# A change to a kernel

A Trainium2 kernel in raw Bass. Each change is traced through the code before it is run; then its result is given, and at the end why.

## The inputs

From the reference program:

~~~python
kernel_name = 'mk_lm_tower_d2_tok_ids512_r4_522131'
~~~

The reference program's inputs, by name, type and shape:

~~~text
x: int32 [64, 256]
L0_tok_weight: float32 [8000, 128]
L0_attn_Wqkv: float32 [384, 128]
L0_attn_temperature: float32 [8, 1, 1]
L0_attn_Wproj: float32 [128, 128]
L0_attn_bproj: float32 [128]
L0_ffn_W_router: float32 [128, 32]
L0_ffn_b_router: float32 [32]
L0_ffn_W_up: float32 [8, 128, 341]
L0_ffn_b_up: float32 [8, 341]
L0_ffn_W_down: float32 [32, 341, 128]
L0_ffn_b_down: float32 [32, 128]
L1_attn_Wq: float32 [128, 1024]
L1_attn_Wk: float32 [128, 1024]
L1_attn_Wv: float32 [128, 1024]
L1_attn_Wo: float32 [1024, 128]
L1_attn_bo: float32 [128]
L1_ffn_gate_w: float32 [128, 8]
L1_ffn_gate_b: float32 [8]
L1_ffn_w1: float32 [8, 128, 256]
L1_ffn_b1: float32 [8, 256]
L1_ffn_w2: float32 [8, 256, 128]
L1_ffn_b2: float32 [8, 128]
~~~

## The kernel

This version passes the check below. Parts that the changes do not touch are left out, as marked.

~~~python
from contextlib import ExitStack
import concourse.bass as bass
from concourse import mybir
F32 = mybir.dt.float32
F16 = mybir.dt.float16
F32R = mybir.dt.float32r
BF16 = mybir.dt.bfloat16
U32 = mybir.dt.uint32
U16 = mybir.dt.uint16
I32 = mybir.dt.int32
ALU = mybir.AluOpType
ACT = mybir.ActivationFunctionType
AX = mybir.AxisListType
P = 128
C = 128
NTOK = 64 * 256
NT = NTOK // P
TG = 4
NG = NT // TG
# ... lines 20 to 22 left out
CAP = NTOK // E0
FF = 341
FCH = (128, 128, FF - 256)
ROW = C + E0
H1 = 8
# ... lines 28 to 34 stand in the diff
AREAS = [E1 * (r + UT) for r in REGS]
BASES = [sum(AREAS[:k]) for k in range(NK)]
NUNS = [2 * TG * (g1 - g0) + E1 for g0, g1 in PORTS]
# ... lines 38 to 59 stand in the diff
    def __init__(self, eng, sem, base=0):
        self.eng, self.sem, self.base, self.n = eng, sem, base, 0
    def done(self, ins):
# ... lines 63 to 66 left out
def lm_tower(nc, x, L0_tok_weight, L0_attn_Wqkv, L0_attn_temperature, L0_attn_Wproj, L0_attn_bproj,
# ... lines 68 to 70 left out
    with ExitStack() as ctx:
        def sb(name, shape, dt=F32):
            return ctx.enter_context(nc.sbuf_tensor(name, shape, dt))
        def sem(name):
            return ctx.enter_context(nc.semaphore(name))
        bank = [ctx.enter_context(nc.psum_tensor(f"bank{n}", [P, 512], F32)) for n in range(8)]
        hbuf = nc.dram_tensor("hbuf", (NTOK, C), F32).ap()
        xrow = nc.dram_tensor("xrow", (NTOK, ROW), F32).ap()
        h3buf = nc.dram_tensor("h3buf", (NTOK, C), F32).ap()
# ... lines 80 to 82 left out
        spread_rows = nc.dram_tensor("spread_rows", (sum(AREAS), XW), F32).ap()
        bundle = nc.dram_tensor("bundle", (E1, P, WB), F32).ap()
# ... lines 85 to 141 left out
        before = sb("before", [P, P])
# ... lines 143 to 235 left out
        ends = sb("ends", [1, NK, E1], U32)
        ui = sb("ui", [P, NK], I32)
        uf = sb("uf", [P, NK])
        row0f = sb("row0f", [P, NK, E1])
# ... lines 240 to 245 left out
        unit_x = sb("unit_x", [P, NK], U32)
        unit_r = sb("unit_r", [P, NK], U32)
        pcf = pc[:].rearrange("p e t -> p (e t)")
        b2s = pcf[:, 3072:4096].rearrange("p (x c) -> p x c", x=E1)
        xu = kb[:, 2592:2592 + XR * XW].rearrange("p (u c) -> p u c", u=XR)
# ... lines 251 to 254 left out
        yw = pcf[:, 1024:1280].rearrange("p (u c) -> p u c", u=2)
        yu = pcf[:, 1280:1792].rearrange("p (u c) -> p u c", u=YR)
        vof = vo_place[:].rearrange("p k n -> p (k n)")
# ... lines 258 to 266 stand in the diff
        res = pcf[:, 3072:4096].rearrange("p (q j c) -> p q j c", q=2, j=TG)
        with ExitStack() as early:
            def sbe(name, shape):
                return early.enter_context(nc.sbuf_tensor(name, shape, F32))
# ... lines 271 to 359 left out
        g_ready = sem("g_ready")
        vo_mm = sem("vo_mm")
        vo_ready = sem("vo_ready")
        s_mm = sem("s_mm")
        max_ready = sem("max_ready")
        exp_ready = sem("exp_ready")
# ... lines 366 to 368 left out
        prT_ready = sem("prT_ready")
        head_mm = sem("head_mm")
        h3_ready = sem("h3_ready")
        h3_out = [sem(f"h3_out{p}") for p in range(2)]
        NB = NTOK // (2 * P)
        GBANK, VBANK, SBANK, TBANK, OBANK = 0, 2, (3, 4), 5, 1
        S_LAG, N_LAG, T_LAG, O_LAG = 1, 2, 4, 5
        PRN = 5
        def there(u, count=NB * H1):
            return not isinstance(u, int) or 0 <= u < count
# ... lines 379 to 385 left out
        lg4_ready = sem("lg4_ready")
# ... lines 387 to 390 left out
        rank_read = sem("rank_read")
# ... lines 392 to 396 left out
        table_ready = sem("table_ready")
        xu_in = [sem(f"xu_in{q}") for q in range(WR)]
# ... lines 399 to 405 stand in the diff
        yw_ready = sem("yw_ready")
        upu_mm = sem("upu_mm")
        hTu_ready = sem("hTu_ready")
        yu_ready = sem("yu_ready")
        z_out = [sem(f"z_out{q}") for q in range(YR)]
        z_in = [sem(f"z_in{p}") for p in range(2)]
        res_step = sem("res_step")
        res_ready = sem("res_ready")
# ... lines 414 to 426 stand in the diff
            return bank[7] if c < INSIDE else bank[(7, 5)[(c - INSIDE) % 2]]
        def free_at(c):
            return c if c <= INSIDE else c - 1
# ... lines 430 to 434 left out
        DTOK = NG * P - ATOK
        PIECES = ((0, 640), (640, 2048), (2048, DTOK))
# ... lines 437 to 447 stand in the diff
            for v in range(1, NP // 2 - 1):
                for w in range(2):
# ... lines 450 to 456 left out
        def _(sp):
# ... lines 458 to 473 left out
            def store_rows(g, p):
                sp.wait_ge(p_ready, g + 1)
                sp.dma_start(xrow_g[bass.ds(g, 1)].rearrange("a p j c -> (a p) j c"), xr[:, p]).then_inc(stored_x[p], 16)
            def one(v, w):
# ... lines 478 to 481 left out
                for p in range(2):
                    g = 2 * i + p
                    sp.wait_ge(h1_ready, g + 1)
                    sp.dma_start(hbuf_g[bass.ds(g, 1)].rearrange("a p j c -> (a p) j c"), h1[:, p]).then_inc(stored[p], 16)
# ... lines 486 to 491 left out
            def load_up(u, p):
                sp.dma_start(wup[:, p], L0_ffn_W_up[bass.ds(u, 1)].rearrange("a h f -> (a h) f")).then_inc(wup_in[p], 16)
            def load_down(e, p):
# ... lines 495 to 497 left out
                sp.dma_start(wdn[FCH[2]:FCH[2] + 1, p, 2], L0_ffn_b_down[bass.ds(e, 1)]).then_inc(wdn_in[p], 16)
# ... lines 499 to 510 left out
            def load_h2(n, p):
                sp.dma_start(hx[:, p], hbuf_b[bass.ds(n, 1)].rearrange("a p j c -> (a p) j c")).then_inc(h2_in[p], 16)
# ... lines 513 to 519 left out
            sp.wait_ge(consts4, 10 + 3 * NK)
# ... lines 521 to 523 left out
            def make_bundle():
                sp.wait_ge(w_c, 16 * (12 + NK))
                sp.wait_ge(b1_ready, 1)
                place = bundle.rearrange("x p c -> p x c")
# ... lines 528 to 531 left out
            def pad_regions(k):
                g1 = PORTS[k][1]
                sp.wait_ge(table_step, PER_TABLE * k + 1)
                for e in range(E1):
                    end = sp.value_load(ends[0:1, k, e:e + 1], min_val=0, max_val=BASES[k] + E1 * REGS[k] - UT)
                    sp.dma_start(spread_rows[bass.ds(end, UT)], padrow[:]).then_inc(padded, 16)
                sp.wait_ge(bundled, 64)
                sp.wait_ge(padded, 16 * E1 * (k + 1))
                sp.wait_ge(spread, 128 * g1)
                sp.wait_ge(table_ready, k + 1)
            def load_unit(t):
                k = portion_of(t)
                j = t - UNIT0[k]
                if t >= WR:
                    sp.wait_ge(yu_ready, t - WR + 1)
                if t >= XR:
                    sp.wait_ge(z_out[(t - XR) % YR], given(t - XR + 1, (t - XR) % YR))
                r = sp.value_load(unit_r[j:j + 1, k:k + 1], min_val=0, max_val=BASES[k] + AREAS[k] - UT)
                sp.dma_start(xu_at(t), spread_rows[bass.ds(r, UT)]).then_inc(xu_in[t % WR], 16)
# ... lines 551 to 564 stand in the diff
                    sp.dma_start(out_g[bass.ds(c - 2, 1)].rearrange("a p j c -> (a p) j c"), res[:, c % 2]).then_inc(out_done[c % 2], 16)
                if c < NG:
                    k = portion(c)
                    if c == PORTS[k][0]:
                        for q in range(YR):
                            sp.wait_ge(z_out[q], given(UNIT0[k + 1], q))
                        for q in range(2):
                            sp.wait_ge(h3_out[q], 16 * PORTS[k][1])
                    sp.dma_start(zx[:, c % 2], zbuf_g[bass.ds(c, 1)].rearrange("a p j c -> (a p) j c")).then_inc(z_in[c % 2], 16)
                    sp.dma_start(h3x[:, c % 2], h3buf_g[bass.ds(c, 1)].rearrange("a p j c -> (a p) j c")).then_inc(z_in[c % 2], 16)
# ... lines 575 to 610 stand in the diff
                sp.wait_ge(out_done[p], 16 * (NG // 2))
        @block.gpsimd
        def _(pool):
# ... lines 614 to 646 left out
            for k in range(NK):
                pool.iota(row0[:, k], pattern=[[REGS[k], E1]], base=BASES[k], channel_multiplier=0).then_inc(consts4, 1)
                pool.iota(ui[:, k:k + 1], pattern=[[0, 1]], base=BASES[k], channel_multiplier=UT).then_inc(consts4, 1)
            pool.wait_ge(consts4, 4 + 2 * NK)
# ... lines 651 to 660 left out
            pool.wait_ge(consts4, 12 + 3 * NK)
# ... lines 662 to 665 left out
            def gather(g, w, p):
                q = 2 * w + p
                pool.tensor_copy(idst[:, q], ids[:, bass.ds(TG * g, TG)]).then_inc(idst_ready, 1)
# ... lines 669 to 740 left out
            def double(g):
                xr4 = xr4s[g % 2]
                pool.wait_ge(xn4_ready, g + 1)
                pool.nop(nofuse=True)
                pool.tensor_copy(xr4[:, 1, :, 0:C], xr4[:, 0, :, 0:C]).then_inc(twice, 1)
            def scatter(g, k, j):
                if k == 0 and j == 0:
                    pool.wait_ge(twice, g + 1)
                    pool.wait_ge(pos_ready, g + 1)
                pool.nop(nofuse=True)
                pool.indirect_dma_start(out=spread_rows, out_offset=bass.IndirectOffsetOnAxis(ap=pos[:, k, j:j + 1], axis=0),
                                        in_=xr4s[g % 2][:, k, j], in_offset=None).then_inc(spread, 16)
            def residual(n):
                i, p = n // 2, n % 2
                pool.wait_ge(h2_in[p], 16 * (i + 1))
                if n >= 2:
                    pool.wait_ge(h3_ready, n - 1)
                pool.tensor_tensor(hb[:, p], hx[:, p], bo[:].unsqueeze(1).to_broadcast([P, 2, C]), ALU.add)\
                    .then_inc(hb_ready, 1)
            def give_unit(t):
                pool.wait_ge(yu_ready, t + 1)
                pool.nop(nofuse=True)
                pool.indirect_dma_start(out=zbuf, out_offset=bass.IndirectOffsetOnAxis(
                    ap=xu_at(t)[:, C + 1:XW].bitcast(U32), axis=0), in_=yu[:, t % YR], in_offset=None,
                    bounds_check=2 * NTOK - 1, oob_is_err=False).then_inc(z_out[t % YR], 16)
            def add_rows(c):
                pool.wait_ge(z_in[c % 2], 32 * (c // 2 + 1))
                if c >= 2:
                    pool.wait_ge(out_done[c % 2], 16 * (c // 2))
                pool.tensor_tensor(res[:, c % 2], zx[:, c % 2, :, 0:C], zx[:, c % 2, :, C:2 * C], ALU.add).then_inc(res_step, 1)
# ... lines 771 to 801 stand in the diff
        def _(act):
            act.wait_ge(consts, 7)
# ... lines 804 to 828 left out
            def probs_turned(g, p):
                act.wait_ge(pT_mm, g + 1)
                act.activation(kb[:, bass.ds(g * P, P)], bank[4 * p + 3][:, 0:P], ACT.Copy).then_inc(pT_ready, 1)
            def one(v, w):
                i = 2 * v + w
                g0, r0 = 2 * i, 2 * (i - 1)
                for p in range(2):
                    act.wait_ge(xT_mm, g0 + p + 1)
                    act.activation(xT[:, p], bank[4 * p][:, :], ACT.Copy).then_inc(xT_ready, 1)
                for p in range(2):
                    for m in range(2):
                        b2 = bank[4 * p + 1 + m][:, :].rearrange("p (j n) -> p j n", j=2)
                        act.wait_ge(kv_mm, 2 * (g0 + p) + m + 1)
# ... lines 842 to 846 left out
                for p in range(2):
                    act.wait_ge(q_mm, g0 + p + 1)
# ... lines 849 to 858 left out
                for p in range(2):
                    act.wait_ge(oT_mm, g0 + p + 1)
# ... lines 861 to 929 left out
            def exps(u, h):
                act.wait_ge(max_ready, u + 1)
                if u >= PRN:
                    act.wait_ge(prT_mm, u - PRN + 1)
                s2 = bank[SBANK[h % 2]]
                act.activation(pr[:, u % PRN, 0:P], s2[:, 0:P], ACT.Exp, bias=nmax[:, h % 4, 0:1],
                               accum_out=rsum[:, h % 4, 0:1])
                act.activation(pr[:, u % PRN, P:3 * P], s2[:, P:3 * P], ACT.Exp, bias=nmax[:, h % 4, 1:2],
                               accum_out=rsum[:, h % 4, 1:2]).then_inc(exp_ready, 1)
                if u + 2 < NB * H1:
                    set_mask(u + 2)
            def set_mask(u):
                if u >= 2:
                    act.wait_ge(exp_ready, u - 1)
# ... lines 944 to 951 left out
            def gates_turned(g):
                act.wait_ge(xT4_mm, g + 1)
                act.activation(xT4, bank[GBANK][:, :], ACT.Copy).then_inc(xT4_ready, 1)
            def gaps(g):
                act.wait_ge(gap_ready, g + 1)
                act.activation(tw[:, 1], gap[:], ACT.Exp).then_inc(gap_exp, 1)
            def unit_step(c):
                x, up, down = STEPS[c]
                act.wait_ge(xy_mm, c + 1)
                if x is not None:
                    act.activation(xTu[:, x % 2], xy_bank(c)[:, 0:P], ACT.Copy).then_inc(xTu_ready, 1)
                if down is not None:
                    if down >= 2:
                        act.wait_ge(yu_ready, down - 1)
                    act.activation(yw[:, down % 2], xy_bank(c)[:, P:2 * P], ACT.Copy, scale=xu_at(down)[:, C:C + 1])\
                        .then_inc(yw_ready, 1)
                if up is not None:
                    act.wait_ge(upu_mm, up + 1)
                    for k in range(2):
# ... lines 971 to 1023 stand in the diff
            dve.tensor_copy(idrowf[:], idrow[:]).then_inc(prep_c, 1)
            dve.wait_ge(consts, 7)
# ... lines 1026 to 1034 left out
            ROOT = 13
            def inv_sqrt(k, steps, v, y, t, h):
# ... lines 1037 to 1040 left out
                elif k == 1:
                    ins = dve.tensor_scalar(t.bitcast(U32), h.bitcast(U32), 1, None, ALU.logical_shift_right)
                elif k == 2:
                    ins = dve.tensor_scalar(y.bitcast(I32), t.bitcast(I32), -1.0, float(0x5F3759DF), ALU.mult, ALU.add)
                elif k == 3:
# ... lines 1046 to 1094 left out
            def one(v, w):
                i = 2 * v + w
                steps = Steps(dve, dve_step, BEFORE + sum(round_steps(j) for j in range(i)))
                g0, r0 = 2 * i, 2 * (i - 1)
# ... lines 1099 to 1109 left out
                for p in range(2):
                    ob = [bank[4 * p + 2 * m][:, 0:2 * (C + H0)] for m in range(2)]
                    for m in range(2):
                        dve.wait_ge(o_mm, 2 * (g0 + p) + m + 1)
                        last = dve.tensor_scalar(den[:, p, 2 * m:2 * m + 2], ob[m].rearrange("p (j n) -> p j n", j=2)[:, :, C:C + H0],
# ... lines 1115 to 1119 left out
                    for m in range(2):
                        for j in range(2):
                            o5 = ob[m][:, j * (C + H0):j * (C + H0) + C].rearrange("p (h d) -> p h d", h=H0)
                            last = dve.tensor_tensor(oo[:, p, 2 * m + j].rearrange("p (h d) -> p h d", h=H0), o5,
# ... lines 1124 to 1313 left out
                n_ = prep_now["steps"] = Steps(dve, prep_step, PREP * n)
# ... lines 1315 to 1333 left out
            def maxima(u, h):
                dve.wait_ge(s_mm, u + 1)
                s2 = bank[SBANK[h % 2]]
                dve.tensor_reduce(nmax[:, h % 4, 0:1], s2[:, 0:P], AX.X, ALU.max, negate=True)
                dve.tensor_reduce(nmax[:, h % 4, 1:2], s2[:, P:3 * P], AX.X, ALU.max, negate=True).then_inc(max_ready, 1)
            def inverses(u, h):
                dve.wait_ge(exp_ready, u + 1)
                dve.reciprocal(rinv[:, h % 4], rsum[:, h % 4]).then_inc(rinv_ready, 1)
            def norm_first(u, h):
                dve.wait_ge(rinv_ready, u + 1)
                dve.tensor_scalar(pr[:, u % PRN, 0:P], pr[:, u % PRN, 0:P], rinv[:, h % 4, 0:1], None, ALU.mult)
            def norm_rest(u, h):
                dve.tensor_scalar(pr[:, u % PRN, P:3 * P], pr[:, u % PRN, P:3 * P], rinv[:, h % 4, 1:2], None, ALU.mult)\
                    .then_inc(pr_ready, 1)
            def turn(u, h):
                dve.wait_ge(prT_mm, u + 1)
                if not isinstance(u, int) or u >= 2:
                    dve.wait_ge(head_mm, u - 1)
                dve.tensor_copy(prT[:, h % 2], bank[TBANK][:, 0:3 * P]).then_inc(prT_ready, 1)
# ... lines 1353 to 1355 left out
            def gate_stats(g):
# ... lines 1357 to 1367 left out
            def gate_root(k):
                if k < ROOT:
                    inv_sqrt(k, gate_steps["now"], mv4[:, :, 1], r4[:, 0], r4[:, 1], r4[:, 2])
            def gate_norm(g):
                gate_steps["now"].wait()
                hh = h3[:].rearrange("p q j c -> p (q j) c")
                if g >= 2:
                    dve.wait_ge(spread, 128 * (g - 1))
                for j in range(TG):
                    ins = dve.tensor_scalar(xr4s[g % 2][:, 0, j, 0:C], hh[:, j], mv4[:, j, 0:1], r4[:, 0, j:j + 1], ALU.subtract, ALU.mult)
                ins.then_inc(xn4_ready, 1)
            def gate_logits(g):
                dve.wait_ge(gate_mm, g + 1)
                dve.tensor_tensor(lg4[:], bank[GBANK][:, 0:TG * E1].rearrange("p (j x) -> p j x", j=TG),
                                  gb[:].unsqueeze(1).to_broadcast([P, TG, E1]), ALU.add).then_inc(lg4_ready, 1)
            def gate_top(g):
# ... lines 1384 to 1395 left out
            def gate_mask(g):
# ... lines 1397 to 1406 left out
            def gate_weights(g):
# ... lines 1408 to 1419 left out
            def gate_place(g):
# ... lines 1421 to 1432 left out
                dve.wait_ge(rank_read, g + 1)
# ... lines 1434 to 1448 left out
            def finish(n, q, i, p):
                dve.wait_ge(head_mm, H1 * n + H1)
                dve.wait_ge(hb_ready, n + 1)
                if not isinstance(n, int) or n >= 2:
                    dve.wait_ge(h3_out[q], 16 * (i - 1 + p))
                dve.tensor_tensor(h3[:, q], bank[OBANK][:, 0:2 * P].rearrange("p (j c) -> p j c", j=2), hb[:, q], ALU.add)\
                    .then_inc(h3_ready, 1)
            TABLE_PARTS = 7
            def table(k, r):
# ... lines 1458 to 1467 left out
                elif r == 3:
                    n_.done(dve.tensor_copy(nun[:], nuni[:]))
                elif r == 4:
                    n_.done(dve.tensor_tensor_scan(cun[:], ones[:, 0:E1], nun[:], 0.0, ALU.mult, ALU.add))
                    n_.done(dve.tensor_scalar(nun[:], nun[:], -float(UT), float(REGS[k]), ALU.mult, ALU.add))
                elif r == 5:
# ... lines 1474 to 1476 left out
                else:
                    n_.done(dve.tensor_scalar(unit_x[:, k:k + 1], ux[:], float(E1 - 1), None, ALU.min))
                    n_.done(dve.tensor_reduce(ur[:], past[:], AX.X, ALU.add))
                    n_.wait()
                    dve.tensor_tensor(unit_r[:, k:k + 1], uf[:, k:k + 1], ur[:], ALU.add).then_inc(table_ready, 1)
                    assert n_.n == PER_TABLE
            def unit_out(c):
                down = STEPS[c][2]
                if down is None:
# ... lines 1486 to 1488 left out
                    dve.wait_ge(z_out[down % YR], 16 * (down // YR))
                dve.nop(nofuse=True)
# ... lines 1491 to 1504 stand in the diff
                        def root_step(root=root):
                            for _ in range(root[2]):
# ... lines 1507 to 1515 stand in the diff
                            inverses(u - N_LAG, (h - N_LAG) % H1)
                        if there(u - S_LAG):
                            maxima(u - S_LAG, (h - S_LAG) % H1)
                        root_step()
                        if there(u - N_LAG):
                            norm_first(u - N_LAG, (h - N_LAG) % H1)
                        root_step()
                        if there(u - N_LAG):
                            norm_rest(u - N_LAG, (h - N_LAG) % H1)
                        root_step()
# ... lines 1526 to 1592 stand in the diff
        def _(pe):
            pe.wait_ge(consts, 7)
# ... lines 1595 to 1619 left out
            def one(v, w):
                i = 2 * v + w
                g0, r0 = 2 * i, 2 * (i - 1)
                for p in range(2):
                    pe.wait_ge(xn_ready, g0 + p + 1)
# ... lines 1625 to 1627 left out
                for p in range(2):
                    pe.wait_ge(xT_ready, g0 + p + 1)
# ... lines 1630 to 1642 left out
                for p in range(2):
                    pe.wait_ge(kv_ready, 4 * (g0 + p) + 4)
# ... lines 1645 to 1649 left out
                for p in range(2):
                    pe.wait_ge(q_ready, g0 + p + 1)
# ... lines 1652 to 1790 left out
            pe.wait_ge(consts4, 14 + 3 * NK)
            PARTS = ((1, 0), (0, 1), (0, 0))
            def turned(n):
                pe.wait_ge(xn3_ready, n + 1)
                if not first(n):
                    pe.wait_ge(vo_ready, 4 * n)
# ... lines 1797 to 1799 left out
            def scores(u, h, p, n):
                s2 = bank[SBANK[h % 2]]
                g = gT[:, h // 2 % 2, (h % 2) * 2 * P:(h % 2 + 1) * 2 * P]
                pe.wait_ge(g_ready, 4 * n + h // 2 + 1)
                pe.wait_ge(mask_set, u + 1)
                pe.matmul(s2[:, 0:P], g[:, 0:P], xT3[:, p, 0:P], start=False, stop=True, skip_group_check=True)
                pe.matmul(s2[:, P:3 * P], g[:, P:2 * P], xT3[:, p], start=False, stop=True, skip_group_check=True)\
                    .then_inc(s_mm, 1)
            def turns(u, h):
                pe.wait_ge(pr_ready, u + 1)
                if u >= 1:
                    pe.wait_ge(prT_ready, u)
                for k in range(3):
                    ins = pe.transpose(bank[TBANK][:, k * P:(k + 1) * P], pr[:, u % PRN, k * P:(k + 1) * P], ident[:])
                ins.then_inc(prT_mm, 1)
            def sums(u, h, p, n):
                o = bank[OBANK]
                pe.wait_ge(prT_ready, u + 1)
                if h == 0:
                    pe.wait_ge(vo_ready, 4 * n + 4)
                    if n >= 1:
                        pe.wait_ge(h3_ready, n)
# ... lines 1822 to 1824 left out
                pe.matmul(o[:, P:2 * P], prT[:, h % 2, 2 * P:3 * P], v1, start=False, stop=(h == H1 - 1),
                          skip_group_check=True).then_inc(head_mm, 1)
            def unit_step(c):
                x, up, down = STEPS[c]
                if upto(free_at(c), 0):
                    pe.wait_ge(xTu_ready, upto(free_at(c), 0))
# ... lines 1831 to 1840 stand in the diff
                    for k in range(2):
                        ins = pe.matmul(xy_bank(c)[:, P:2 * P], hTu[:, down % 3, k], wu_at(down)[:, F1 + k * C:F1 + (k + 1) * C],
                                        start=(k == 0), stop=(k == 1))
                ins.then_inc(xy_mm, 1)
                if up is not None:
                    pe.wait_ge(xTu_ready, up + 1)
                    if upto(free_at(c), 1):
                        pe.wait_ge(hTu_ready, upto(free_at(c), 1))
                    for k in range(2):
# ... lines 1850 to 1884 stand in the diff
                            for m, (a, b) in enumerate(PARTS):
                                ins = pe.matmul(bank[VBANK][:, :], x_part[b][:, p, (h % 2) * P:(h % 2 + 1) * P],
                                                wvo_part[a][:, 4 * (h // 2):4 * (h // 2) + 4], start=(m == 0), stop=(m == 2))
                            ins.then_inc(vo_mm, 1)
                        if there(u - T_LAG):
# ... lines 1890 to 1899 stand in the diff
                pe.wait_ge(xn4_ready, g + 1)
                for j in range(TG):
                    ins = pe.transpose(bank[GBANK][:, j * P:(j + 1) * P], xr4s[g % 2][:, 0, j, 0:C], ident[:])
                ins.then_inc(xT4_mm, 1)
            def gate_products(g):
                pe.wait_ge(xT4_ready, g + 1)
                for j in range(TG):
                    ins = pe.matmul(bank[GBANK][:, j * E1:(j + 1) * E1], xT4[:, j * P:(j + 1) * P], gw[:], start=True, stop=True)
                ins.then_inc(gate_mm, 1)
            def gate_ranks(g):
                pe.wait_ge(mask_ready, g + 1)
                for j in range(TG + 1):
                    o = bank[VBANK][:, j * E1:(j + 1) * E1]
                    if j < TG:
                        pe.matmul(o, beforeb[:], mask[:, j], start=True, stop=(j == 0))
                    for k in range(j):
                        ins = pe.matmul(o, onesb[:], mask[:, k], start=(j == TG and k == 0), stop=(k == j - 1))
                ins.then_inc(rank_mm, 1)
# ... lines 1918 to 1948 stand in the diff
        'L1_ffn_w1', 'L1_ffn_b1', 'L1_ffn_w2', 'L1_ffn_b2']
def kernel(**inputs):
# ... lines 1951 to 1956 left out
    for name in _INS:
        a = _np.ascontiguousarray(inputs[name])
        arrays[f"in_{name}_dram"] = a
        args.append(nc.dram_tensor(f"in_{name}_dram", a.shape, _mybir.dt.from_np(a.dtype), kind="ExternalInput").ap())
    args.append(nc.dram_tensor("out_0_dram", (64, 256, C), F32, kind="ExternalOutput").ap())
    lm_tower(nc, *args)
    r = _run(nc, [arrays], core_ids=[0])
    return r.results[0]["out_0_dram"]
~~~

## The check

Each version is built for the chip and then run in the instruction-level simulator with its race detector on. The run must end, and the outputs must be finite and agree with the reference within bounds. A version can fail by a data race, a semaphore race, a deadlock, NaN or inf, wrong values, a read of memory that it has not written, or a refusal by the build. The simulator fills memory that was never written with NaN and refuses most reads of bytes that still belong to an earlier tile.

## Change 1, to the kernel above

~~~diff
--- before.py
+++ after.py
@@ -28,7 +28,8 @@
 E1, F1 = 8, 256
 BIG = 1e30
 UT = P
-PORTS = ((0, 13), (13, 21), (21, 26), (26, 32))
+PORTS = ((0, 14), (14, 22), (22, 27), (27, 30), (30, 32))
+NKA = 3
 NK = len(PORTS)
 XR, WR, YR = 11, 8, 4
 REGS = [(g1 - g0) * TG * P + UT for g0, g1 in PORTS]
@@ -38,22 +39,23 @@
 UNIT0 = [sum(NUNS[:k]) for k in range(NK + 1)]
 WB = F1 + 2 * C + 2 + C
 LAGS = ((0, 1, 2), (0, 1, 3))
-END0, ER = UNIT0[NK - 1], 12
+END0, ER = UNIT0[NKA], 12
+RING = END0 + WR
 XW = C + 2
 NOWHERE = 1 << 20
 def portion(g):
     return [k for k, (g0, g1) in enumerate(PORTS) if g0 <= g < g1][0]
 def place_steps():
-    steps, at = [], {}
+    steps, at, ends, slot = [], {}, [], 0
     for k, (g0, g1) in enumerate(PORTS):
-        lags = LAGS[k == NK - 1]
+        lags = LAGS[k >= NKA]
+        slot = max(slot, (g1 + 2) * 2 * H1)
         for r in range(NUNS[k] + lags[2]):
-            unit = [UNIT0[k] + r - d if 0 <= r - d < NUNS[k] else None for d in lags]
-            slot = (g1 + 2) * 2 * H1 + r
-            if slot < NTOK // (2 * P) * H1:
-                at[slot] = len(steps)
-            steps.append(unit)
-    return steps, at
+            at[slot + r] = len(steps)
+            steps.append([UNIT0[k] + r - d if 0 <= r - d < NUNS[k] else None for d in lags])
+        slot += NUNS[k] + lags[2]
+        ends.append(slot)
+    return steps, at, ends
 def first(i):
     return isinstance(i, int) and i == 0
 class Steps:
@@ -258,9 +260,9 @@
         xu_end = pr_place[:].rearrange("p k n -> p (k n)")[:, 0:ER * XW].rearrange("p (u c) -> p u c", u=ER)
         wu_end = vof[:, 0:4 * WB].rearrange("p (u c) -> p u c", u=4)
         def xu_at(t):
-            return xu[:, t % XR] if t < END0 else xu_end[:, (t - END0) % ER]
+            return xu[:, t % XR] if t < RING else xu_end[:, (t - RING) % ER]
         def wu_at(t):
-            q = t % WR if t < END0 else (t - END0) % ER
+            q = t % WR if t < RING else (t - RING) % ER
             return wu[:, q] if q < 6 else wu_more[:, q - 6] if q < WR else wu_end[:, q - WR]
         zx = junk[:].bitcast(F32).rearrange("p (q j c) -> p q j c", q=2, j=TG)
         h3x = pcf[:, 2048:3072].rearrange("p (q j c) -> p q j c", q=2, j=TG)
@@ -399,7 +401,7 @@
         end_in = xu_in + [sem(f"end_in{q}") for q in range(WR, ER)]
         def end_there(j):
             q = j % ER
-            return 32 * (j // ER + 1 + (len(range(q, END0, WR)) if q < WR else 0))
+            return 32 * (j // ER + 1 + (len(range(q, RING, WR)) if q < WR else 0))
         xy_mm = sem("xy_mm")
         xTu_ready = sem("xTu_ready")
         bundled = sem("bundled")
@@ -414,13 +416,23 @@
         out_done = [sem(f"out_done{p}") for p in range(2)]
         NU = E0 // 4
         NP = NG // 2
-        STEPS, STEP_AT = place_steps()
-        INSIDE = len(STEP_AT)
+        def portion_of(t):
+            return [k for k in range(NK) if UNIT0[k] <= t < UNIT0[k + 1]][0]
+        def gated(i):
+            return 0 <= i < NG
+        STEPS, STEP_AT, STEP_END = place_steps()
+        U = NB * H1
+        NI = -(-(STEP_END[-1] + 4) // (2 * H1))
+        INSIDE = min(c for u, c in STEP_AT.items() if u >= U + H1)
+        SLOT_OF = {STEPS[c][0]: u for u, c in STEP_AT.items() if STEPS[c][0] is not None}
+        LOADS = {}
+        for t, u in SLOT_OF.items():
+            early = u - 4 if t < RING else max(u - 4 - min(3, (t - RING) // 2), (PORTS[portion_of(t)][1] + 1) * 2 * H1 + H1 + 1)
+            LOADS.setdefault(early, []).append(t)
+        assert UNIT0[NKA] % WR == 0 and SLOT_OF[RING] >= U + H1
         PER_TABLE = 11
         def upto(c, d):
             return sum(st[d] is not None for st in STEPS[:max(c, 0)])
-        def portion_of(t):
-            return [k for k in range(NK) if UNIT0[k] <= t < UNIT0[k + 1]][0]
         def xy_bank(c):
             return bank[6] if c < INSIDE else bank[(6, 1)[(c - INSIDE) % 2]]
         def up_bank(c):
@@ -437,11 +449,10 @@
         LAST_PIECES = tuple((k * 1024, (k + 1) * 1024) for k in range(4))
         COUNTS = HIGH + 1 + 16 + 1
         RESULT_AT = {}
-        for k, (g0, g1) in enumerate(PORTS):
-            ended = (g1 + 2) * 2 * H1 + NUNS[k] + 2 + 6
+        for k, (g0, g1) in enumerate(PORTS[:-1]):
             for g in range(g0, g1):
-                if ended + 4 * (g - g0) + 3 < NB * H1:
-                    RESULT_AT[ended + 4 * (g - g0)] = g
+                RESULT_AT[STEP_END[k] + 6 + 4 * (g - g0)] = g
+        assert list(RESULT_AT.values()) == list(range(PORTS[-1][0]))
         def rounds(eng, one):
             for w in range(2):
                 one(0, w)
@@ -551,14 +562,19 @@
                 e = sp.value_load(unit_x[j:j + 1, k:k + 1], min_val=0, max_val=E1 - 1)
                 sp.dma_start(wu_at(t), bundle[bass.ds(e, 1)].rearrange("a p c -> (a p) c")).then_inc(xu_in[t % WR], 16)
             def load_end(t):
-                j = t - END0
-                if j >= ER:
+                k, q = portion_of(t), t - RING
+                j = t - UNIT0[k]
+                if q == 0:
+                    sp.wait_ge(head_mm, U)
+                if q >= ER:
                     sp.wait_ge(z_out[(t - ER) % YR], given(t - ER + 1, (t - ER) % YR))
-                r = sp.value_load(unit_r[j:j + 1, NK - 1:NK], min_val=0, max_val=BASES[NK - 1] + AREAS[NK - 1] - UT)
-                sp.dma_start(xu_at(t), spread_rows[bass.ds(r, UT)]).then_inc(end_in[j % ER], 16)
-                if j >= WR and j % 2 == 0:
-                    e = sp.value_load(unit_x[j:j + 1, NK - 1:NK], min_val=0, max_val=E1 - 1)
-                    sp.dma_start(wu_at(t), bundle[bass.ds(e, 1)].rearrange("a p c -> (a p) c")).then_inc(end_in[j % ER], 16)
+                r = sp.value_load(unit_r[j:j + 1, k:k + 1], min_val=0, max_val=BASES[k] + AREAS[k] - UT)
+                sp.dma_start(xu_at(t), spread_rows[bass.ds(r, UT)]).then_inc(end_in[q % ER], 16)
+                if q % 2 == 0:
+                    if q < WR:
+                        sp.wait_ge(yu_ready, t - WR + 1)
+                    e = sp.value_load(unit_x[j:j + 1, k:k + 1], min_val=0, max_val=E1 - 1)
+                    sp.dma_start(wu_at(t), bundle[bass.ds(e, 1)].rearrange("a p c -> (a p) c")).then_inc(end_in[q % ER], 16)
             def turn_result(c):
                 if c >= 2:
                     sp.wait_ge(res_ready, c - 1)
@@ -575,36 +591,24 @@
             def store_h(n):
                 sp.wait_ge(h3_ready, n + 1)
                 sp.dma_start(h3buf_b[bass.ds(n, 1)].rearrange("a p j c -> (a p) j c"), h3[:, n % 2]).then_inc(h3_out[n % 2], 16)
-            for u in range(NB * H1):
+            for u in range(NI * 2 * H1):
                 n, h = u // H1, u % H1
                 i, p = n // 2, n % 2
                 if h == 1 and n + 2 < NB:
                     sp.wait_ge(hb_ready, n + 1)
                     sp.wait_ge(xn3_ready, n + 1)
                     load_h2(n + 2, p)
-                if h == O_LAG and n >= 1:
+                if h == O_LAG and 1 <= n <= NB:
                     store_h(n - 1)
                 if u == 2 * H1:
                     make_bundle()
                 for k in range(NK):
-                    if (i, p, h) == (PORTS[k][1] + 1, 1, 4):
+                    if (i, p, h) == (PORTS[k][1] + 1, 1, 4 if k < NK - 1 else 0):
                         pad_regions(k)
-                if u + 4 in STEP_AT and STEPS[STEP_AT[u + 4]][0] is not None:
-                    load_unit(STEPS[STEP_AT[u + 4]][0])
+                for t in LOADS.get(u, ()):
+                    (load_unit if t < RING else load_end)(t)
                 if u in RESULT_AT:
                     turn_result(RESULT_AT[u])
-            store_h(NB - 1)
-            late = len(RESULT_AT)
-            turn_result(late)
-            pad_regions(NK - 1)
-            sp.wait_ge(yu_ready, END0)
-            sp.wait_ge(head_mm, NB * H1)
-            for t in range(UNIT0[NK - 1], UNIT0[NK]):
-                load_end(t)
-                if t - UNIT0[NK - 1] == 2 * XR and late + 1 < PORTS[NK - 1][0]:
-                    turn_result(late + 1)
-                if t - UNIT0[NK - 1] == 3 * XR and late + 2 < PORTS[NK - 1][0]:
-                    turn_result(late + 2)
             for c in range(PORTS[NK - 1][0], NG + 2):
                 turn_result(c)
             for p in range(2):
@@ -771,31 +775,25 @@
             def add_residual(c):
                 pool.wait_ge(res_step, c + 1)
                 pool.tensor_tensor(res[:, c % 2], res[:, c % 2], h3x[:, c % 2], ALU.add).then_inc(res_ready, 1)
-            for u in range(NB * H1):
+            for u in range(NI * 2 * H1):
                 n, h = u // H1, u % H1
                 i, p = n // 2, n % 2
-                if h == 0:
+                if h == 0 and n < NB:
                     residual(n)
-                if i >= 2 and 1 <= h <= TG:
-                    pool.wait_ge(exp_ready, u - 1)
+                if gated(i - 2) and i <= NG and 1 <= h <= TG:
+                    if u - 1 <= U:
+                        pool.wait_ge(exp_ready, u - 1)
                     scatter(i - 2, p, h - 1)
+                if i == NG + 1 and p == 0:
+                    scatter(NG - 1, h // TG, h % TG)
                 if u - 2 in STEP_AT and STEPS[STEP_AT[u - 2]][2] is not None:
                     give_unit(STEPS[STEP_AT[u - 2]][2])
-                if (p, h) == (1, 0) and i >= 1:
+                if (p, h) == (1, 0) and gated(i - 1):
                     double(i - 1)
-                if u - 2 in RESULT_AT:
+                if u - 2 in RESULT_AT and u < U:
                     add_rows(RESULT_AT[u - 2])
-                if u - 3 in RESULT_AT:
+                if u - 3 in RESULT_AT and u <= U:
                     add_residual(RESULT_AT[u - 3])
-            for k in range(2):
-                for j in range(TG):
-                    scatter(NG - 2, k, j)
-            double(NG - 1)
-            for k in range(2):
-                for j in range(TG):
-                    scatter(NG - 1, k, j)
-            for t in range(UNIT0[NK - 1], UNIT0[NK]):
-                give_unit(t)
             for q in range(YR):
                 pool.wait_ge(z_out[q], given(UNIT0[NK], q))
         @block.scalar
@@ -971,53 +969,43 @@
                         ins = act.activation(hTu[:, up % 3, k], up_bank(c)[:, k * P:(k + 1) * P], ACT.Relu,
                                              bias=wu_at(up)[:, F1 + 2 * C + k:F1 + 2 * C + k + 1])
                     ins.then_inc(hTu_ready, 1)
-            def heads(i, last):
+            def load_weights(t):
+                q = t - RING
+                k = portion_of(t)
+                j = t - UNIT0[k]
+                act.wait_ge(yu_ready, t - (WR if q < WR else ER) + 1)
+                e = act.value_load(unit_x[j:j + 1, k:k + 1], min_val=0, max_val=E1 - 1)
+                act.dma_start(wu_at(t), bundle[bass.ds(e, 1)].rearrange("a p c -> (a p) c")).then_inc(end_in[q % ER], 16)
+            def heads(i):
                 for p in range(2):
                     n = 2 * i + p
                     for h in range(H1):
                         u = H1 * n + h
                         if u - 1 in STEP_AT:
                             unit_step(STEP_AT[u - 1])
-                        if (p, h) == (1, 1) and there(i - 1):
+                        for t in LOADS.get(u, ()):
+                            if t >= RING and (t - RING) % 2:
+                                if t - RING < WR:
+                                    act.wait_ge(head_mm, U)
+                                act.wait_ge(table_ready, portion_of(t) + 1)
+                                load_weights(t)
+                        if (p, h) == (1, 1) and gated(i - 1):
                             gates_turned(i - 1)
-                        if h % 2 == 0:
+                        if h % 2 == 0 and n < NB:
                             act.wait_ge(g_mm, 4 * n + h // 2 + 1)
                             act.activation(gT[:, h // 2 % 2], bank[GBANK][:, :], ACT.Copy).then_inc(g_ready, 1)
-                        if h < 4:
+                        if h < 4 and n < NB:
                             act.wait_ge(vo_mm, 4 * n + h + 1)
                             act.activation(vo[:, p, h % 2, (h // 2) * 512:(h // 2 + 1) * 512], bank[VBANK][:, :], ACT.Copy)\
                                 .then_inc(vo_ready, 1)
-                        if h == 5 and not (last and p == 1):
+                        if h == 5 and n + 1 < NB:
                             turned(n + 1, 1 - p)
                         if there(u - S_LAG):
                             exps(u - S_LAG, (h - S_LAG) % H1)
-                        if (p, h) == (1, 5) and there(i - 1):
+                        if (p, h) == (1, 5) and gated(i - 1):
                             gaps(i - 1)
-            heads(0, False)
-            for i in range(1, NB // 2 - 1):
-                heads(i, False)
-            heads(NB // 2 - 1, True)
-            exps(NB * H1 - 1, H1 - 1)
-            gates_turned(NG - 1)
-            gaps(NG - 1)
-            def load_weights(t):
-                j = t - END0
-                if j >= ER:
-                    act.wait_ge(yu_ready, t - ER + 1)
-                e = act.value_load(unit_x[j:j + 1, NK - 1:NK], min_val=0, max_val=E1 - 1)
-                act.dma_start(wu_at(t), bundle[bass.ds(e, 1)].rearrange("a p c -> (a p) c")).then_inc(end_in[j % ER], 16)
-            act.wait_ge(table_ready, NK)
-            act.wait_ge(yu_ready, END0)
-            for j in range(WR):
-                load_weights(END0 + j)
-            act.wait_ge(head_mm, NB * H1)
-            for c in range(INSIDE, len(STEPS)):
-                x = STEPS[c][0]
-                if x is not None:
-                    ahead = x + WR - 1
-                    if (ahead - END0) % 2 and ahead - END0 >= WR and ahead < UNIT0[NK]:
-                        load_weights(ahead)
-                unit_step(c)
+            for i in range(NI):
+                heads(i)
         @block.vector
         def _(dve):
             dve.wait_ge(w_in, 16 * 7)
@@ -1491,14 +1479,22 @@
                 dve.scalar_tensor_tensor(out=yu[:, down % YR], in0=wu_at(down)[:, F1 + 2 * C + 2:WB],
                                          scalar=xu_at(down)[:, C:C + 1], in1=yw[:, down % 2], op0=ALU.mult, op1=ALU.add)\
                     .then_inc(yu_ready, 1)
-            def slots(i, last):
+            def results(c):
+                p = c % 2
+                dve.wait_ge(z_in[p], 32 * (c // 2 + 1))
+                if c >= 2:
+                    dve.wait_ge(out_done[p], 16 * (c // 2))
+                dve.tensor_tensor(res[:, p], zx[:, p, :, 0:C], zx[:, p, :, C:2 * C], ALU.add).then_inc(res_step, 1)
+                dve.wait_ge(res_step, c + 1)
+                dve.tensor_tensor(res[:, p], res[:, p], h3x[:, p], ALU.add).then_inc(res_ready, 1)
+            def slots(i):
                 for p in range(2):
                     n = 2 * i + p
                     for h in range(H1):
                         u = H1 * n + h
-                        if h in (1, 2, 3) and not (last and p == 1):
+                        if h in (1, 2, 3) and n + 1 < NB:
                             root = [prep_root, 5 * (h - 1), 1, 1]
-                        elif p == 0 and h in (6, 7) and there(i - 1):
+                        elif p == 0 and h in (6, 7) and gated(i - 1):
                             root = [gate_root, 7 * (h - 6), 1, 2]
                         else:
                             root = [None, 0, 0, 0]
@@ -1507,9 +1503,9 @@
                                 root[0](root[1])
                                 root[1] += 1
                             root[2], root[3] = root[3], root[2]
-                        if (p, h) == (1, 7) and there(i - 1):
+                        if (p, h) == (1, 7) and gated(i - 1):
                             gate_place(i - 1)
-                        if (p, h) == (1, 3) and there(i - 1):
+                        if (p, h) == (1, 3) and gated(i - 1):
                             gate_logits(i - 1)
                         root_step()
                         if there(u - N_LAG):
@@ -1526,67 +1522,28 @@
                         if there(u - T_LAG):
                             turn(u - T_LAG, (h - T_LAG) % H1)
                         root_step()
-                        if h == 0 and not (last and p == 1):
+                        if h == 0 and n + 1 < NB:
                             prep_stats(n + 1, 1 - p, i + p)
-                        if h == 3 and not (last and p == 1):
+                        if h == 3 and n + 1 < NB:
                             prep_norm(n + 1, 1 - p)
-                        if h == 6 and not (last and p == 1):
+                        if h == 6 and n + 1 < NB:
                             split(n + 1, 1 - p)
                         if h == O_LAG - 1 and there(u - O_LAG):
                             finish(n - 1, 1 - p, i, p)
-                        if (p, h) in GATE_SLOTS and there(i - 1):
+                        if (p, h) in GATE_SLOTS and gated(i - 1):
                             GATE_SLOTS[p, h](i - 1)
                         if u - 1 in STEP_AT:
                             unit_out(STEP_AT[u - 1])
                         for k in range(NK):
                             if i == PORTS[k][1] + 1 and p == 0 and h < TABLE_PARTS:
                                 table(k, h)
+                        if u - 2 in RESULT_AT and u >= U:
+                            results(RESULT_AT[u - 2])
             split(0, 0)
             GATE_SLOTS = {(0, 5): gate_stats, (0, 7): gate_norm, (1, 4): gate_top,
                           (1, 5): gate_mask, (1, 6): gate_weights}
-            slots(0, False)
-            slots(1, False)
-            for i in range(2, NB // 2 - 1):
-                slots(i, False)
-            slots(NB // 2 - 1, True)
-            U = NB * H1
-            inverses(U - 2, H1 - 2)
-            maxima(U - 1, H1 - 1)
-            norm_first(U - 2, H1 - 2)
-            norm_rest(U - 2, H1 - 2)
-            turn(U - 4, H1 - 4)
-            inverses(U - 1, H1 - 1)
-            norm_first(U - 1, H1 - 1)
-            norm_rest(U - 1, H1 - 1)
-            turn(U - 3, H1 - 3)
-            turn(U - 2, H1 - 2)
-            turn(U - 1, H1 - 1)
-            finish(NB - 1, 1, NB // 2, 0)
-            gate_stats(NG - 1)
-            for k in range(ROOT):
-                gate_root(k)
-            gate_norm(NG - 1)
-            gate_logits(NG - 1)
-            gate_top(NG - 1)
-            gate_mask(NG - 1)
-            gate_weights(NG - 1)
-            gate_place(NG - 1)
-            for r in range(TABLE_PARTS):
-                table(NK - 1, r)
-            def results(c):
-                p = c % 2
-                dve.wait_ge(z_in[p], 32 * (c // 2 + 1))
-                if c >= 2:
-                    dve.wait_ge(out_done[p], 16 * (c // 2))
-                dve.tensor_tensor(res[:, p], zx[:, p, :, 0:C], zx[:, p, :, C:2 * C], ALU.add).then_inc(res_step, 1)
-                dve.wait_ge(res_step, c + 1)
-                dve.tensor_tensor(res[:, p], res[:, p], h3x[:, p], ALU.add).then_inc(res_ready, 1)
-            late = len(RESULT_AT)
-            for c in range(INSIDE, len(STEPS)):
-                unit_out(c)
-                for r in range(3):
-                    if c - INSIDE == (4, 27, 38)[r] and late + r < PORTS[NK - 1][0]:
-                        results(late + r)
+            for i in range(NI):
+                slots(i)
             for c in range(PORTS[NK - 1][0], NG):
                 results(c)
         @block.tensor
@@ -1831,10 +1788,10 @@
                 if upto(free_at(c), 2):
                     pe.wait_ge(yw_ready, upto(free_at(c), 2))
                 if x is not None:
-                    if x < END0:
+                    if x < RING:
                         pe.wait_ge(xu_in[x % WR], 32 * (x // WR + 1))
                     else:
-                        pe.wait_ge(end_in[(x - END0) % ER], end_there(x - END0))
+                        pe.wait_ge(end_in[(x - RING) % ER], end_there(x - RING))
                     ins = pe.transpose(xy_bank(c)[:, 0:P], xu_at(x)[:, 0:C], ident[:])
                 if down is not None:
                     pe.wait_ge(hTu_ready, down + 1)
@@ -1850,35 +1807,35 @@
                         ins = pe.matmul(up_bank(c)[:, k * P:(k + 1) * P], wu_at(up)[:, k * P:(k + 1) * P], xTu[:, up % 2],
                                         start=True, stop=True)
                     ins.then_inc(upu_mm, 1)
-            def slots(i, last):
+            def slots(i):
                 for p in range(2):
                     n = 2 * i + p
                     for h in range(H1):
                         u = H1 * n + h
-                        if h == 0:
+                        if h == 0 and n < NB:
                             pe.wait_ge(parts_split, n + 3)
-                        if (p, h) == (1, 1) and there(i - 1):
-                            pe.wait_ge(g_ready, 4 * n + 1)
+                        if (p, h) == (1, 1) and gated(i - 1):
+                            pe.wait_ge(g_ready, min(4 * n + 1, 4 * NB))
                             gate_turn(i - 1)
-                        if (p, h) == (1, 3) and there(i - 1):
-                            pe.wait_ge(g_ready, 4 * n + 2)
+                        if (p, h) == (1, 3) and gated(i - 1):
+                            pe.wait_ge(g_ready, min(4 * n + 2, 4 * NB))
                             gate_products(i - 1)
-                        if h % 2 == 0:
-                            if (p, h) == (1, 2) and there(i - 1):
+                        if h % 2 == 0 and n < NB:
+                            if (p, h) == (1, 2) and gated(i - 1):
                                 pe.wait_ge(xT4_ready, i)
-                            if (p, h) == (1, 4) and there(i - 1):
+                            if (p, h) == (1, 4) and gated(i - 1):
                                 pe.wait_ge(lg4_ready, i)
                             for k in range(2):
                                 for m, (a, b) in enumerate(PARTS):
                                     ins = pe.matmul(bank[GBANK][:, k * 2 * P:(k + 1) * 2 * P], wqk_part[a][:, h + k], x_part[b][:, p],
                                                     start=(m == 0), stop=(m == 2))
                             ins.then_inc(g_mm, 1)
-                        if h == 5 and not (last and p == 1):
+                        if h == 5 and n + 1 < NB:
                             turned(n + 1)
                         if there(u - S_LAG):
                             scores(u - S_LAG, (h - S_LAG) % H1, p if h >= S_LAG else 1 - p, n if h >= S_LAG else n - 1)
-                        if h < 4:
-                            if h == 0 and p == 0 and there(i - 2):
+                        if h < 4 and n < NB:
+                            if h == 0 and p == 0 and gated(i - 2):
                                 pe.wait_ge(rank_read, i - 1)
                             if h > 0:
                                 pe.wait_ge(vo_ready, 4 * n + h)
@@ -1890,10 +1847,16 @@
                             turns(u - T_LAG, (h - T_LAG) % H1)
                         if there(u - O_LAG):
                             sums(u - O_LAG, (h - O_LAG) % H1, p if h >= O_LAG else 1 - p, n if h >= O_LAG else n - 1)
-                        if (p, h) == (1, 6) and there(i - 1):
-                            if not last:
+                        if (p, h) == (1, 6) and gated(i - 1):
+                            if n + 1 < NB:
                                 pe.wait_ge(xT3_ready, n + 2)
+                            if n >= NB:
+                                pe.wait_ge(vo_ready, 4 * NB)
+                                pe.wait_ge(rank_read, i - 1)
                             gate_ranks(i - 1)
+                        if u == U + H1:
+                            pe.wait_ge(prT_ready, U)
+                            pe.wait_ge(h3_ready, NB)
                         if u in STEP_AT:
                             unit_step(STEP_AT[u])
             def gate_turn(g):
@@ -1918,31 +1881,8 @@
             for k in range(2):
                 pe.matmul(bank[SBANK[k]][:, 0:3 * P], ident[:], causal[:], start=True, stop=True).then_inc(masks_begun, 1)
             turned(0)
-            slots(0, False)
-            slots(1, False)
-            for i in range(2, NB // 2 - 1):
-                slots(i, False)
-            slots(NB // 2 - 1, True)
-            U = NB * H1
-            scores(U - 1, H1 - 1, 1, NB - 1)
-            turns(U - 4, H1 - 4)
-            sums(U - 5, H1 - 5, 1, NB - 1)
-            turns(U - 3, H1 - 3)
-            sums(U - 4, H1 - 4, 1, NB - 1)
-            turns(U - 2, H1 - 2)
-            sums(U - 3, H1 - 3, 1, NB - 1)
-            turns(U - 1, H1 - 1)
-            sums(U - 2, H1 - 2, 1, NB - 1)
-            sums(U - 1, H1 - 1, 1, NB - 1)
-            pe.wait_ge(rank_read, NG - 1)
-            gate_turn(NG - 1)
-            gate_products(NG - 1)
-            pe.wait_ge(lg4_ready, NG)
-            gate_ranks(NG - 1)
-            pe.wait_ge(rank_read, NG)
-            pe.wait_ge(h3_ready, NB)
-            for c in range(INSIDE, len(STEPS)):
-                unit_step(c)
+            for i in range(NI):
+                slots(i)
 _INS = ['x', 'L0_tok_weight', 'L0_attn_Wqkv', 'L0_attn_temperature', 'L0_attn_Wproj', 'L0_attn_bproj',
         'L0_ffn_W_router', 'L0_ffn_b_router', 'L0_ffn_W_up', 'L0_ffn_b_up', 'L0_ffn_W_down', 'L0_ffn_b_down',
         'L1_attn_Wq', 'L1_attn_Wk', 'L1_attn_Wv', 'L1_attn_Wo', 'L1_attn_bo', 'L1_ffn_gate_w', 'L1_ffn_gate_b',
~~~

### Trace

1. Hunks in order.
- `PORTS`, `NKA`: five portions instead of four; sizes `REGS`, `AREAS`, `NUNS`, `ends`, `unit_x`, `unit_r`.
- `END0`, `RING`, `place_steps`: every unit step gets a slot; returns `ends`.
- `xu_at`, `wu_at`, `end_there`: the 12-deep ring begins at `RING`.
- Constants: `U`, `NI`, `INSIDE`, `SLOT_OF`, `LOADS`, `RESULT_AT`.
- SP: `load_end` per portion, even weights on SP; loop over `NI * 2 * H1`; tail removed.
- GpSimd: scatters, `double`, `give_unit` moved into the loop; tail removed.
- ScalarE: `load_weights` for odd ring units, inside `heads`; tail removed.
- - VectorE: `results` moved up, `slots` guarded by `n + 1 < NB` and `gated`; tail removed.
- TensorE: `RING` in `unit_step`, guards in `slots`, banks 0, 1, 2, 5; tail removed.

2. Numbers. `NG`=32, `NB`=64, `U`=512. `NUNS` = 120, 72, 48, 32, 24; `UNIT0` = 0, 120, 192, 240, 272, 296. `END0`=240, `RING`=248. Unit index within a portion stays at or below 119, inside 128 partitions.
Slots: portion 0 starts at 16*16=256 and ends at 378; portion 1 at 384, ends 458; portion 2 at 29*16=464, ends 514; portion 3 at max(514, 512)=514, ends 514+32+3=549; portion 4 at max(549, 544)=549, ends 576. `NI`=ceil(580/16)=37. `INSIDE` is the step at slot 520, c=122+74+50+6=252. Asserts: 240%8=0, and unit 248 has slot 522, at least 520. Both hold.

3. Are regions padded before their first load? `pad_regions(k)` falls at u=252, 380, 460, 508 and, for k=4, 33*16+8=536. First loads fall at 252, 380, 460, 510 and 549-7=542. Padding precedes loads within a slot, so this holds. Portion 3's loads at 536 to 538 follow `pad_regions(4)`, which needs `table_ready` 5 from VectorE slot 534. VectorE slot 534 handles step 533, down=256, loaded long before. No cycle there.

4. Does the gate of group 31 still get its inputs? `finish(63)` is at u=516 (`there(511)`), `gate_stats(31)` at u=517, `gate_norm` at 519, `double(31)` at 520, `gate_place(31)` at 527, `scatter(NG - 1, h // TG, h % TG)` at 528 to 535, which waits `twice` 32 and `pos_ready` 32. The table for k=4 starts at 528. All come in order.

5. PSUM after attention. Bank 0 at (1,1), i=32: `pe.wait_ge(g_ready, min(4 * n + 1, 4 * NB))` gives 256, every ScalarE copy of it; VectorE's read of bank 0 for group 30 was waited for at i=31 by `pe.wait_ge(lg4_ready, i)`. Bank 2: `pe.wait_ge(vo_ready, 4 * NB)` and `rank_read` 31. At i=31, where `turned` is skipped for n=63, `sums` for head 0 waits `vo_ready` 4*63+4=256 at h=5, before `gate_ranks(30)` at h=6. Banks 1 and 5 become unit banks from c=252, slot 520, directly after `pe.wait_ge(prT_ready, U)` and `pe.wait_ge(h3_ready, NB)`. Closed.

6. Memory taken over by the ring. `xu_end` sits in `pr_place`, `wu_end` in `vof`. SP waits `head_mm` 512 at q=0, ScalarE does so for every odd q below 8. `head_mm` 512 follows the last `sums`, hence the last reads of `pr` and `vo`. Can those waits be met? The last `sums` is at TensorE slot 516, its `exps(511)` at ScalarE u=512; the first waits are at SP u=518 and ScalarE u=519. They can.

7. The waits of the ring's first weights on ScalarE. For q below 8, `wu_at(t)` reuses the slot of unit t-8, so `act.wait_ge(yu_ready, t - (WR if q < WR else ER) + 1)` asks for that unit's output. Where does ScalarE itself produce for that unit? In `heads`, slot u runs `unit_step(STEP_AT[u - 1])` first and then `for t in LOADS.get(u, ())`. In `unit_step`, the `down` branch writes `yw[:, down % 2]` and increments `yw_ready`. VectorE's `yu` reads that as `in1=yw[:, down % 2]` and only then increments `yu_ready`.
Portion 3 has lags (0, 1, 3), as `LAGS[k >= NKA]` is `LAGS[1]`. Unit 240+q has x at slot 514+q and down at slot 517+q, which ScalarE issues at its u=518+q.

8. Trips.
- t=249, q=1: slot 523, `early`=523-4-min(3, 0)=519. It needs `yu_ready` 242, unit 241: down at slot 518, ScalarE u=519, issued just before the load. Satisfied.
- t=251, q=3: slot 525, `early`=525-4-min(3, 3//2)=525-4-1=520; the other bound, 31*16+9=505, is smaller. It needs `yu_ready` 251-8+1=244, that is unit 243. Unit 243's down is at slot 517+3=520, and ScalarE issues that step at u=521.
So at u=520 ScalarE waits for a count that needs its own `yw` activation one slot later in the same stream.

9. Could something else raise the count? `yu_ready` has one printed increment, in `unit_out`, one per unit; unit 242 brings it to 243. VectorE's wait before that read lies in left-out lines, but the read of `yw` for unit 243 needs ScalarE's write, so a correct `unit_out` waits on `yw_ready`. The Trainium skill's architecture page says each engine has its own instruction stream and meets the others only through semaphores, and its PSUM page calls ScalarE's queue strict FIFO, so the u=521 activation cannot overtake the wait. The cycle is ScalarE wait, VectorE `yu` of unit 243, ScalarE `yw` of unit 243.

10. Does the same hold for SP's even units? t=250 waits on SP at u=519 for unit 242; SP does not produce any operand of unit 242 after that point, since units up to 247 were requested at 517 or earlier. It only delays SP. For q of 8 or more ScalarE waits for unit t-12, down at slot u-9 or earlier, issued at u-8 or earlier, before the load at u-7. Those close; q=5 and q=7 have the same defect as q=3 (`early` 521 and 522 against 523 and 525).

11. Remaining places. `RESULT_AT` gives 384 to 436, 464 to 492, 520 to 536 and 555, 559, 563. GpSimd takes those below `U`, VectorE those whose u is at least 512; no result is done twice. Scatter waits on `exp_ready` stop at value 512, which is reached.

12. Weighing. Nothing traced before slot 520 goes wrong: padding, banks and buffer reuse close. At ScalarE u=520 the wait for `yu_ready` 244 stands ahead of the only activation that lets VectorE reach 244, on every schedule. TensorE, VectorE and SP then stop behind it. The forecast is a hang; the remaining doubt is VectorE's left-out wait on `yw_ready`.

Verdict before the run: it deadlocks (chance of passing: 5 in 100).

### Result

The version deadlocked.

~~~text
DeadlockException: Deadlock detected!
simulate(): machine quiescent with 5 timeline(s) still parked — deadlock:
  Core 0: ACT waits for DVE, DVE waits for ACT.
  Core 0: ACT is stuck at I-22321 (TensorLoad, kernel.py:977): yu_ready (Sem243) is 243 and must be >= 244. DVE I-39018 (TensorScalarPtr, kernel.py:1479) would add 1, but comes 1 instruction after I-39017, where DVE is stuck; 52 more instructions would add to it.
  Core 0: DVE is stuck at I-39017 (EventSemaphore, just before kernel.py:1479): yw_ready (Sem240) is 243 and must be >= 244. ACT I-22337 (Activation, kernel.py:964) would add 1, but comes 6 instructions after I-22321, where ACT is stuck; 52 more instructions would add to it.
  Core 0: PE is stuck at I-56234 (EventSemaphore, just before kernel.py:1807): xTu_ready (Sem238) is 246 and must be >= 247. ACT I-22335 (Activation, kernel.py:960) would add 1, but comes 5 instructions after I-22321, where ACT is stuck; 49 more instructions would add to it.
  Core 0: PL is stuck at I-14537 (EventSemaphore, just before kernel.py:767): yu_ready (Sem243) is 243 and must be >= 244. DVE I-39018 (TensorScalarPtr, kernel.py:1479) would add 1, but comes 1 instruction after I-39017, where DVE is stuck; 52 more instructions would add to it.
  Core 0: SP is stuck at I-8779 (TensorLoad, kernel.py:576): yu_ready (Sem243) is 243 and must be >= 245. DVE I-39018 (TensorScalarPtr, kernel.py:1479) would add 1, but comes 1 instruction after I-39017, where DVE is stuck; 52 more instructions would add to it.
~~~

## Trying a fix

Step 8 found it: ACT's wait for `yu_ready` 244 is the odd load of unit 251 at u=520, while ACT's own `yw_ready` 244 follows at u=521. DVE, PE, PL and SP stand behind. Units 253 and 255, named in step 10, share the slip.

~~~diff
--- before.py
+++ after.py
@@ -428,5 +428,5 @@
         LOADS = {}
         for t, u in SLOT_OF.items():
-            early = u - 4 if t < RING else max(u - 4 - min(3, (t - RING) // 2), (PORTS[portion_of(t)][1] + 1) * 2 * H1 + H1 + 1)
+            early = u - 4 if t < RING else u - 3 if t < RING + WR else max(u - 7, (PORTS[portion_of(t)][1] + 1) * 2 * H1 + H1 + 1)
             LOADS.setdefault(early, []).append(t)
         assert UNIT0[NKA] % WR == 0 and SLOT_OF[RING] >= U + H1
~~~

Units 248 to 255 now load at 519+q, a slot after ScalarE's down step 518+q of the unit whose weights they replace. Later units wait for t-12 and keep u-7 or their bound, except 256 and 257, which gain some lead. Units 256 to 259 are requested between the delayed ones, but on separate semaphores. SP's wait for `head_mm` and, from unit 249 on, its even waits still precede its reuse of `xu_in`. The main risk is a hidden second fault after slot 520, such as one in the gate work. Chance of passing: 77 in 100.

The patched version passed the check.

The run confirms that the cycle is gone and none follows; it was not run on a chip. The patch cures the fault and gives up lead: units 250 to 255 load up to four slots later, and 248 and 249 one, even SP units that step 10 cleared. "except 256 and 257, which gain some lead" is false: `min(3, (t - RING) // 2)` was already 3, so both keep u-7. "Later units wait for t-12" fails for 256 and 258, whose SP loads have no such wait.

## Why change 1 failed

A wait must not stand ahead of an instruction of its own engine on which the awaited count depends; here that is the `yw` activation of unit 243. The rule comes from the code and the Trainium skill's PSUM page: ScalarE's queue is strict FIFO. In the earlier kernel the first ring loads came after `act.wait_ge(yu_ready, END0)`, when ScalarE had issued every older step. A chip would hang too; not run there.

The trace in hindsight. The trace's forecast was right; steps 7 and 8 decided it. Step 5 has one false detail: "Banks 1 and 5 become unit banks from c=252, slot 520". At c=252 the index `(c - INSIDE) % 2` is 0, giving banks 6 and 7; banks 1 and 5 come first at c=253, slot 521, still after both waits. Step 9 rested on left-out lines of `unit_out` for VectorE's wait on `yw_ready`; I-39017 settles that, and with it the doubt of step 12. Step 10's units q=5 and q=7 recount to 521 and 522 against 523 and 525; the patched version loads them at 524 and 526.

To carry over. When a prefetch with a buffer-reuse wait is moved into an engine's step loop, compare for each trip the slot where it waits with the slot where the same engine issues its own part of the awaited step, notably where the lead grows while the reuse distance is still the shorter one.
